# A change to a kernel

A Trainium2 kernel in raw Bass for eight cores. Each change is traced through the code before it is run; then its result is given, and at the end why.

## The inputs

From the reference program:

~~~python
kernel_name = 'mk_conv_seq_d4_conv_nchw512_r2_236206'
~~~

The reference program's inputs, by name, type and shape, before any split over the cores:

~~~text
x: float32 [8, 256, 32, 32]
L0_conv_gn_w: float32 [256]
L0_conv_gn_b: float32 [256]
L0_conv_wq: float32 [256, 256]
L0_conv_bq: float32 [256]
L0_conv_wk: float32 [256, 256]
L0_conv_bk: float32 [256]
L0_conv_wv: float32 [256, 256]
L0_conv_bv: float32 [256]
L0_conv_wp: float32 [256, 256]
L0_conv_bp: float32 [256]
L1_conv_gn_gamma: float32 [256]
L1_conv_gn_beta: float32 [256]
L1_conv_wq: float32 [256, 256]
L1_conv_bq: float32 [256]
L1_conv_wk: float32 [256, 256]
L1_conv_bk: float32 [256]
L1_conv_wv: float32 [256, 256]
L1_conv_bv: float32 [256]
L1_conv_wp: float32 [256, 256]
L1_conv_bp: float32 [256]
L2_conv_Wq: float32 [32, 256]
L2_conv_bq: float32 [32]
L2_conv_Wk: float32 [32, 256]
L2_conv_bk: float32 [32]
L2_conv_Wv: float32 [256, 256]
L2_conv_bv: float32 [256]
L2_conv_gamma: float32 [1]
L3_conv_w_proj: float32 [256, 768]
L3_conv_b_proj: float32 [768]
L3_conv_w_out: float32 [256, 256]
L3_conv_b_out: float32 [256]
~~~

## The kernel

This version passes the check below. Parts that the changes do not touch are left out, as marked.

~~~python
from contextlib import ExitStack
import concourse.bass as bass
from concourse import mybir
F32 = mybir.dt.float32
F32R = mybir.dt.float32r
ALU = mybir.AluOpType
ACT = mybir.ActivationFunctionType
AX_X = mybir.AxisListType.X
CORES = 8
P = 128
C = 256
CT = C // P
N = 1024
NT = N // P
CH = 512
NCH = N // CH
TCH = CH // P
GROUPS = 32
GN_EPS = 1e-6
D = 32
H = 8
HG = P // D
NG = H // HG
ST = 3 * D
SCALE_C = float(C) ** -0.5
SCALE_D = float(D) ** -0.5
DMA = 16
VW = C + 2
BLK = NG * NCH
STEPS3 = BLK * NT
RING3 = 3
PB3 = 5
PAIRS = HG * TCH
SINGLES = NCH * PAIRS
STEP_MAX = SINGLES // NT
LEAD = 4
MAX_FIRST = 4
PV_BANK, DEN_BANK, MAX_BANK = 3, 4, 5
MAX_BANKS = 3
SUM_AT = 4
DIVIDE_AT = 3
DIVIDE_PARTS = 4
ROWS_AT = 4
PROJ_AT = 7
STACKS = [("q", 0, (0,)), ("k", 0, (0,)), ("k", 0, (1,)), ("q", 0, (1,)), ("k", 1, (0, 1)), ("q", 1, (0, 1))]
POOL_STACK = 3
POOL_HEADS = 2
LAG = (2, 2, 3)
SMALL = {}
for _l in range(2):
    for _name in ("gn_w", "gn_b", "bq", "bk", "bv", "bp"):
# ... lines 52 to 56 left out
NS = _at
def build(nc, x, consts, small_dram, w_gn, w2, w3, out):
    ctx = ExitStack()
    with ctx:
        def sb(name, shape, dt=F32):
            return ctx.enter_context(nc.sbuf_tensor(name, shape, dt))
        def sem(name):
            return ctx.enter_context(nc.semaphore(name))
        def sems(name, n):
            return [sem(f"{name}{i}") for i in range(n)]
        banks = ctx.enter_context(nc.psum_tensor("banks", [P, 8, CH], F32))
# ... lines 68 to 72 left out
        PB = 3
# ... lines 74 to 98 left out
        def col(l, name):
            at, width = SMALL[l, name]
            return small[:, at:at + width]
# ... lines 102 to 109 left out
        stacks = [[turned[:, g, 1 - part].rearrange("p (c h) n -> p c h n", c=NCH) for part in range(2)] for g in range(NG)]
        split_at = [a[:, t, :] for a in (u_hi, u_lo) for t in range(CT)]
        split_at += [v.rearrange("p (a j) c -> p a (j c)", a=2)[:, a, :] for v in (v_hi, v_lo) for a in range(2)]
        qk3 = [[(split_at[4 * g + 2 * part], split_at[4 * g + 2 * part + 1]) for part in range(2)] for g in range(NG)]
# ... lines 114 to 121 left out
        half_max = sb("half_max", [P, 2, PAIRS, NCH])
# ... lines 123 to 145 left out
        stacked, pool_stacked, ones_placed = sems("stacked", len(STACKS)), sem("pool_stacked"), sem("ones_placed")
        first_made, first_done = sem("first_made"), sem("first_done")
        max3_made, max3_done, head_max_made, rows_made, rows_done = (sem(n) for n in ("max3_made", "max3_done", "head_max_made", "rows_made", "rows_done"))
        rows_placed = sems("rows_placed", BLK)
        ring3_full, ring3_free, pv3_made, pv3_copied = sem("ring3_full"), sem("ring3_free"), sem("pv3_made"), sem("pv3_copied")
        sum3_done, sum3_used, den3_made = sem("sum3_done"), sem("sum3_used"), sem("den3_made")
        inverted, heads_div, proj_made, out_done, stored = (sem(n) for n in ("inverted", "heads_div", "proj_made", "out_done", "stored"))
        def tile(t):
            return slice(t * P, (t + 1) * P)
        def chunk(ch):
            return slice(ch * CH, (ch + 1) * CH)
        def pair(first):
            return banks[:, first:first + 2, :].rearrange("p a n -> p (a n)")
        def value_banks(j2):
            return 4 + 2 * (j2 % 2)
        def turned_half(part, it, half):
            return turned[:, it // TCH, part, half * TCH:(half + 1) * TCH, tile(it % TCH)]
        def turn_bank(half):
            return banks[:, 4 + half, :].rearrange("p (j n) -> p j n", n=P)
        def halves_turned(it, half):
            return NCH * it + half + 1
        VW_BANK = 4
        BIAS_BANK, BIAS = 6, 8
        O_BIAS_BANK = 7
        UNITS = [("q", 0, 0), ("k", 0, 0), ("v", 0, 0), ("v", 0, 1), ("k", 0, 1), ("q", 0, 1),
                 ("q", 1, 0), ("k", 1, 0), ("v", 0, 2), ("v", 0, 3), ("k", 1, 1), ("q", 1, 1)]
        UNIT_BANKS = (0, 1, 6, 7)
        BESIDE = 2
        LATE = 1
        FIRST_BANK = 2
        START3 = [("unit", 2), ("unit", 3), ("unit", 4), ("unit", 5), ("first", 0), ("unit", 6), ("first", 1), ("unit", 7), ("first", 2),
                  ("unit", 8), ("first", 3), ("unit", 9), ("unit", 10)]
        def unit_bank(n):
            return banks[:, UNIT_BANKS[n % len(UNIT_BANKS)], :]
        def qk_before(n):
            return sum(kind != "v" for kind, _, _ in UNITS[:n])
        def unit_whole(k):
            return probs3[PB3 - 1][:, k % HG, :]
        def stack_of(kind, g, ch):
            n = [k == kind and of == g and ch in chunks for k, of, chunks in STACKS].index(True)
            return stacked[n], 3 * DMA * (HG - POOL_HEADS if n == POOL_STACK else HG)
        def unit_index(kind, g, ch):
            return UNITS.index((kind, g, ch))
        RING = []
        for _s in range(STEPS3):
            if _s % NT == ROWS_AT + 1 and _s // NT + 1 < BLK:
                RING.append(("rows", _s // NT + 1, 0))
            RING += [("score", _s, hd) for hd in range(HG)]
        def ring(*use):
            n = RING.index(use)
            return n, banks[:, RING_BANK[n], :]
        def ring_before(use):
            return max((n + 1 for n in range(use) if RING_BANK[n] == RING_BANK[use]), default=0)
        def maxima_before(s):
            return min(MAX_FIRST + (STEP_MAX + 2) * s, STEP_MAX * (s + LEAD), (BLK - 1) * SINGLES)
        def maxima_by(s):
            return range(maxima_before(s), maxima_before(s + 1))
        WIDE_FROM = min(s for s in range(STEPS3) if maxima_before(s) == (BLK - 1) * SINGLES) + 1
        four_from = RING.index(("score", WIDE_FROM, 0))
        RING_BANK = [n % RING3 if n < four_from else (MAX_BANK, 0, 1, 2)[(n - four_from) % 4] for n in range(len(RING))]
        def max_bank(c):
            return banks[:, MAX_BANK + c % MAX_BANKS, :]
        def row_bank(n):
            return (ring("rows", n, 0)[1] if n else banks[:, PV_BANK, :])[0:PAIRS, 0:P]
        def proj_bank(t):
            return banks[:, MAX_BANK + 1 + t, :]
        def rows_turned(n):
            return (ring3_full, ring("rows", n, 0)[0] + 1) if n else (rows_made, 1)
        def rows_copied(n):
            return (ring3_free, ring("rows", n, 0)[0] + 1) if n else (rows_done, 1)
        def sum_pairs(s):
            return range((s - SUM_AT) // 2, (s - SUM_AT) // 2 + 1) if s >= SUM_AT and s % 2 == 0 else range(0)
        def stack(eng, n, of_group, done):
            kind, g, chunks = STACKS[n]
            part = "qk".index(kind)
            lo_row, at = (2, 1)[part], slice(chunks[0] * CH, (chunks[-1] + 1) * CH)
            eng.wait_ge(unit_lo, qk_before(unit_index(kind, g, chunks[-1]) + 1))
            for hd in of_group:
                for r in range(3):
                    src = qk3[g][part][r == lo_row][D * hd:D * (hd + 1), at]
                    dst = stacks[g][part][D * r:D * (r + 1), chunks[0]:chunks[-1] + 1, hd, :]
                    src = src.rearrange("p (c n) -> p c n", n=CH)
                    eng.dma_start(dst.bitcast(F32), src.bitcast(F32)).then_inc(done, DMA)
        block = ctx.enter_context(nc.Block())
        @block.sync
        def _(sp):
# ... lines 232 to 239 left out
            def place_rows(n):
                sp.wait_ge(*rows_copied(n))
                dst = stacks[n // NCH][0][ST:ST + 1, n % NCH, :, :].rearrange("p h (t q) -> p (h t) q", q=P)
                sp.dma_start(dst.bitcast(F32), max_rows[n % 2].bitcast(F32)).then_inc(rows_placed[n], DMA)
            for n in range(POOL_STACK):
                stack(sp, n, range(HG), stacked[n])
# ... lines 246 to 251 left out
            for ch in range(NCH):
                for t in range(CT):
                    sp.wait_ge(out_done, CT * ch + t + 1)
                    sp.dma_start(out[:, t, chunk(ch)], xa[:, t, chunk(ch)]).then_inc(stored, DMA)
            sp.wait_ge(stored, DMA * NCH * CT)
        @block.tensor
        def _(pe):
            mm = nc.tensor.matmul
            def mm3(dst, lhs, rhs, first, last):
                for n, (i, j) in enumerate(((0, 0), (0, 1), (1, 0))):
                    ins = mm(dst, lhs[i], rhs[j], start=first and n == 0, stop=last and n == 2)
                return ins
            def halves(both, *at):
                return [b[at] for b in both]
            full = slice(0, P)
            h_both, u_both, v_both = (h_hi, h_lo), (u_hi, u_lo), (v_hi, v_lo)
            def make_u_weights(l):
                pe.wait_ge(wqk_loaded[l], DMA)
                if l:
                    pe.wait_ge(exp_done[l - 1], NT)
                for t in range(CT):
                    for m in range(CT):
                        ins = mm(banks[:, 0, t * C:(t + 1) * C], raw[:, l, 0, m, tile(t)], raw[:, l, 1, m, :], start=m == 0, stop=m == CT - 1)
                ins.then_inc(uw_made[l], 1)
            def make_v_weights(l, t):
                if t == 0:
                    pe.wait_ge(wvp_loaded[l], DMA)
                for m in range(CT):
                    mm(banks[:, VW_BANK + t, 0:C], raw[:, l, 2, m, tile(t)], raw[:, l, 3, m, :], start=m == 0, stop=m == CT - 1)
            def make_v_weights_bias(l, t):
                for m in range(CT):
                    ins = mm(banks[:, VW_BANK + t, C:VW], raw[:, l, 0, m, tile(t)], col(l, "bk")[:, m:m + 1].to_broadcast([P, VW - C]), start=m == 0, stop=m == CT - 1)
                ins.then_inc(vw_made[l], 1)
            def make_u_bias(l):
                pe.wait_ge(bq_wide_set, l + 1)
                for t in range(CT):
                    for m in range(CT):
                        mm(banks[:, BIAS_BANK, BIAS + t:BIAS + t + 1], raw[:, l, 1, m, tile(t)], col(l, "bq")[:, m:m + 1], start=m == 0, stop=m == CT - 1)
                for m in range(CT):
                    ins = mm(banks[:, BIAS_BANK, BIAS + CT:BIAS + CT + 1], bq_wide[:, l, m, :], col(l, "bk")[:, m:m + 1], start=m == 0, stop=m == CT - 1)
                ins.then_inc(u_bias_made[l], 1)
            def make_o_bias(l):
                pe.wait_ge(v_lo_done[l], 4)
                for t in range(CT):
                    for m in range(CT):
                        ins = mm(banks[:, O_BIAS_BANK, t:t + 1], raw[:, l, 3, m, tile(t)], col(l, "bv")[:, m:m + 1], start=m == 0, stop=m == CT - 1)
                ins.then_inc(o_bias_made[l], 1)
            def make_out_bias():
                pe.wait_ge(out_w_loaded, DMA)
                pe.wait_ge(v_lo_done[2], 1)
                for t in range(CT):
                    for g in range(NG):
                        ins = mm(banks[:, VW_BANK, t:t + 1], out_w[:, g, tile(t)], col(3, "b")[:, 2 * NG + g:2 * NG + g + 1], start=g == 0, stop=g == NG - 1)
                ins.then_inc(out_b_made, 1)
            def group_mean(l):
                pe.wait_ge(mv_made[l], CT)
                mm(banks[:, 6, 0:CT], gmean, mv[:, :, 0], start=True, stop=True).then_inc(gmean_made[l], 1)
            def group_variance(l):
                pe.wait_ge(gvar_in[l], 1)
                mm(banks[:, 7, 0:CT], gmean, vv[:, :], start=True, stop=True).then_inc(gvar_made[l], 1)
            def convolve_u(l, k):
                which, ch = k % 2, k // 2
# ... lines 314 to 364 left out
            def turn(l, it):
                pe.wait_ge(p_done[l], it + 1)
                for half in range(NCH):
                    if it == 0:
                        pe.wait_ge(v_lo_done[l], 3)
                    else:
                        pe.wait_ge(turned_lo[l], halves_turned(it - 1, half))
                    for j in range(TCH):
                        ins = nc.tensor.transpose(turn_bank(half)[:, j, :], probs[:, it % PB, tile(half * TCH + j)], ident)
                    ins.then_inc(turn_made[l], 1)
            def weigh(l, ch, mt, keys):
                if keys[0] == 0:
                    if ch == 0 and mt == 1 and l < 2:
                        pe.wait_ge(o_bias_done[l], 1)
                    if mt == 0:
                        pe.wait_ge(turned_lo[l], halves_turned(TCH * (ch + 1) - 1, NCH - 1))
                    if ch == 0:
                        pe.wait_ge(v_lo_done[l], NT // 2)
# ... lines 383 to 389 left out
            def attend(l):
                all_keys, early, late = range(NT), range(NT // 2), range(NT // 2, NT)
                if l < 2:
                    for k in range(4):
                        convolve_u(l, k)
                        if l == 0 and k < CT:
                            make_v_weights(0, k)
                            make_v_weights_bias(0, k)
                    convolve_values(l, 0)
                    convolve_values(l, 1)
                else:
                    convolve_u(l, 0)
                    convolve_u(l, 1)
                    convolve_values(l, 0)
                    convolve_values(l, 1)
                    convolve_u(l, 2)
                    convolve_u(l, 3)
                    make_out_bias()
                scores(l, 0)
                scores(l, 1)
                convolve_values(l, 2)
                convolve_values(l, 3)
                for it in range(2, NT):
                    scores(l, it)
                    if l < 2 and it == 2:
                        make_o_bias(l)
                    if it >= LAG[l]:
                        turn(l, it - LAG[l])
                if l < 2:
                    weigh(l, 0, 0, all_keys)
                    turn(l, NT - 2)
                else:
                    weigh(l, 0, 0, early)
                    turn(l, NT - 3)
                    weigh(l, 0, 0, late)
                    turn(l, NT - 2)
                weigh(l, 0, 1, early)
                turn(l, NT - 1)
                weigh(l, 0, 1, late)
                if l < 2:
                    weigh(l, 1, 0, all_keys)
                    weigh(l, 1, 1, all_keys)
# ... lines 432 to 448 left out
            def convolve3(n):
                kind, g, at = UNITS[n]
                dst = unit_bank(n)
                pe.wait_ge(lo_done[3], CT * ((at if kind != "v" else at // 2) + 1))
                if n == 0:
                    pe.wait_ge(w3_lo, 3)
                if BESIDE <= n < 2 * BESIDE:
                    pe.wait_ge(x_new[2], CT + 1 + n - BESIDE)
                if n >= 4:
                    if UNITS[n - 4][0] == "v":
                        pe.wait_ge(unit_hi, n - 3)
                    else:
                        pe.wait_ge(unit_full, qk_before(n - 3))
                if kind == "v":
                    for e in range(2):
                        for t in range(CT):
                            ins = mm3(dst[:, e * C:(e + 1) * C], halves(h_both, full, t, tile(2 * at + e)), halves(w_qkv3, full, 2, t), t == 0, t == CT - 1)
                else:
                    for t in range(CT):
                        ins = mm3(dst, halves(w_qkv3, full, "qk".index(kind), t, tile(g)), halves(h_both, full, t, chunk(at)), t == 0, t == CT - 1)
                ins.then_inc(unit_made, 1)
            def first_maxima(half, t):
                pe.wait_ge(unit_hi, 1 + unit_index("k", 0, half))
                if half or t:
                    pe.wait_ge(first_done, NCH * (half * TCH + t))
                for hd in range(HG):
                    rows = slice(D * hd, D * (hd + 1))
                    ins = mm(banks[:, FIRST_BANK + hd, :], qk3[0][0][0][rows, tile(t)], qk3[0][1][0][rows, chunk(half)], start=True, stop=True)
                    if hd % 2:
                        ins.then_inc(first_made, 1)
            def row_max3(c):
                n, m = 1 + c // SINGLES, c % SINGLES
                hd, t, half = m // (NCH * TCH), m // NCH % TCH, m % NCH
                g, ch = n // NCH, n % NCH
                if m == 0:
                    pe.wait_ge(*stack_of("q", g, ch))
                    pe.wait_ge(pool_stacked, 3 * POOL_HEADS * DMA)
                    for key_chunk in range(NCH):
                        pe.wait_ge(*stack_of("k", g, key_chunk))
                if c == 0:
                    pe.wait_ge(first_done, 2 * NCH * TCH)
                    pe.wait_ge(unit_hi, len(UNITS))
                    pe.wait_ge(unit_full, qk_before(len(UNITS)))
                if c >= MAX_BANKS:
                    pe.wait_ge(max3_done, c - MAX_BANKS + 1)
                mm(max_bank(c), stacks[g][0][0:ST, ch, hd, tile(t)], stacks[g][1][0:ST, half, hd, :], start=True, stop=True).then_inc(max3_made, 1)
            def turn_max3(n):
                pe.wait_ge(head_max_made, n + 1)
                if n:
                    pe.wait_ge(ring3_free, ring_before(ring("rows", n, 0)[0]))
                mm(row_bank(n), head_max[:, n, :], ident, start=True, stop=True).then_inc(rows_turned(n)[0], 1)
            def score3(s, hd):
                n = s // NT
                g, ch, jt = n // NCH, n % NCH, s % NT
                if jt == 0 and hd == 0:
                    if n == 0:
                        pe.wait_ge(unit_full, qk_before(len(UNITS)))
                        pe.wait_ge(unit_hi, len(UNITS))
                        pe.wait_ge(first_done, 2 * NCH * TCH)
                        pe.wait_ge(*stack_of("q", 0, 0))
                        for key_chunk in range(NCH):
                            pe.wait_ge(*stack_of("k", 0, key_chunk))
                    pe.wait_ge(ones_placed, g + 1)
                    pe.wait_ge(rows_placed[n], DMA)
                use, dst = ring("score", s, hd)
                before = ring_before(use)
                if before:
                    pe.wait_ge(ring3_free, before)
                if use == four_from:
                    pe.wait_ge(max3_done, (BLK - 1) * SINGLES)
                mm(dst, stacks[g][1][0:ST + 1, jt // TCH, hd, tile(jt % TCH)], stacks[g][0][0:ST + 1, ch, hd, :], start=True, stop=True).then_inc(ring3_full, 1)
            def weigh3(s):
                n, jt = s // NT, s % NT
                pe.wait_ge(ring3_free, ring("score", s, HG - 1)[0] + 1)
                if s == 0:
                    pe.wait_ge(rows_done, 1)
                if jt == 0 and n:
                    pe.wait_ge(pv3_copied, n)
                for hd in range(HG):
                    ins = mm(banks[D * hd:D * (hd + 1), PV_BANK, :], v3[:, jt, (n // NCH * HG + hd) * D:(n // NCH * HG + hd + 1) * D],
                             probs3[s % PB3][:, hd, :], start=jt == 0, stop=jt == NT - 1)
                ins.then_inc(pv3_made, 1)
            def add_denominators(s, first, last):
                for hd in range(HG):
                    ins = mm(banks[D * hd:D * (hd + 1), DEN_BANK, :], ones[:, :], probs3[s % PB3][:, hd, :], start=first, stop=last)
                return ins
            def denominators(k):
                n, at = k // (NT // 2), k % (NT // 2)
                pe.wait_ge(sum3_done, k + 1)
                if at == 0 and n:
                    pe.wait_ge(inverted, (DIVIDE_PARTS - 1) * (n - 1) + 1)
                ins = add_denominators(2 * k, at == 0, at == NT // 2 - 1)
                ins.then_inc(sum3_used, 1)
            def project(ch, t, groups):
                pe.wait_ge(heads_div, groups[-1] * NCH + ch + 1)
                if ch:
                    pe.wait_ge(out_done, t + 1)
                elif t == 0:
                    pe.wait_ge(max3_done, (BLK - 1) * SINGLES)
                for group in groups:
                    ins = mm(proj_bank(t), out_w[:, group, tile(t)], heads[:, group, chunk(ch)], start=group == 0, stop=group == NG - 1)
                if groups[-1] == NG - 1:
                    ins.then_inc(proj_made, 1)
            weigh(2, 1, 0, range(NT // 2))
            for n in range(BESIDE):
                convolve3(n)
            weigh(2, 1, 0, range(NT // 2, NT))
            first_maxima(0, 0)
            weigh(2, 1, 1, range(3))
            first_maxima(0, 1)
            weigh(2, 1, 1, range(3, 6))
            first_maxima(0, 2)
            weigh(2, 1, 1, range(6, NT))
            first_maxima(0, 3)
            for what, n in START3:
                if what == "unit":
                    convolve3(n)
                else:
                    first_maxima(1, n)
            turn_max3(0)
            for n in range(len(UNITS) - LATE, len(UNITS)):
                convolve3(n)
            for c in range(maxima_before(0)):
                row_max3(c)
            for s in range(STEPS3):
                n, jt = s // NT, s % NT
                maxima = list(maxima_by(s))
                for hd in range(HG):
                    score3(s, hd)
                    for c in maxima[hd:hd + 1]:
                        row_max3(c)
                for c in maxima[HG:]:
                    row_max3(c)
                if s:
                    weigh3(s - 1)
                for k in sum_pairs(s):
                    denominators(k)
                if jt == ROWS_AT and n + 1 < BLK:
                    turn_max3(n + 1)
                if n == BLK - 1 and jt == PROJ_AT:
                    for t in range(CT):
                        project(0, t, range(NG))
            for t in range(CT):
                project(1, t, range(1))
            denominators(STEPS3 // 2 - 2)
            add_denominators(STEPS3 - 2, False, False)
            pe.wait_ge(ring3_free, ring("score", STEPS3 - 1, HG - 1)[0] + 1)
            add_denominators(STEPS3 - 1, False, True).then_inc(den3_made, 1)
            weigh3(STEPS3 - 1)
            for t in range(CT):
                project(1, t, range(1, NG))
        @block.scalar
        def _(act):
# ... lines 602 to 605 left out
            def split_u_weights(l):
                act.wait_ge(uw_made[l], 1)
                run(u_w[0].rearrange("p t c -> p (t c)"), banks[:, 0, :], ACT.Copy).then_inc(uw_hi_done[l], 1)
            def split_v_weights(l):
                act.wait_ge(vw_made[l], CT)
                run(v_w[0][:, :, :], banks[:, VW_BANK:VW_BANK + CT, 0:VW], ACT.Copy).then_inc(vw_hi_done[l], 1)
            def normalise(l, ch):
                act.wait_ge(norm_made[l], 1)
                for t in range(CT):
                    run(h_hi[:, t, chunk(ch)], xa[:, t, chunk(ch)], ACT.Identity, bias=gn_t[:, t:t + 1], scale=gn_s[:, t:t + 1]).then_inc(hi_done[l], 1)
            def split_input(l, ch, tiles=range(CT)):
                for t in tiles:
                    act.wait_ge(x_new[l - 1], CT * ch + t + 1)
                    run(h_hi[:, t, chunk(ch)], xa[:, t, chunk(ch)], ACT.Copy).then_inc(hi_done[l], 1)
            def split_u(l, k):
                which, ch = k % 2, k // 2
                act.wait_ge(u_made[l], k + 1)
                if l < 2:
                    if k == 0:
                        act.wait_ge(u_bias_done[l], 1)
                    run(u_hi[:, which, chunk(ch)], banks[:, k, :], ACT.Identity, bias=u_b[:, l, which:which + 1]).then_inc(u_hi_done[l], 1)
                else:
                    run((q2, k2)[which][:, chunk(ch)], banks[0:ST, k, :], ACT.Identity, bias=col(2, ("bq", "bk")[which])[0:ST, :]).then_inc(u_hi_done[l], 1)
            def split_values(l, j2):
                act.wait_ge(v_made[l], j2 + 1)
                first = value_banks(j2)
                run(v_hi[:, 2 * j2:2 * j2 + 2, :], banks[:, first:first + 2, 0:C], ACT.Copy).then_inc(v_hi_done[l], 1)
            def exps(l, it):
                act.wait_ge(bias_set[l], it + 1)
                if it >= PB:
                    act.wait_ge(turn_made[l], halves_turned(it - PB, NCH - 1))
                run(probs[:, it % PB, :], pair(2 * (it % 2)), ACT.Exp, bias=bias[:, it:it + 1], scale=SCALE_C if l < 2 else 1.0,
                    accum_out=den[:, it:it + 1]).then_inc(exp_done[l], 1)
            def split_turned(l, it):
                for half in range(NCH):
                    act.wait_ge(turn_made[l], halves_turned(it, half))
                    run(turned_half(0, it, half), turn_bank(half), ACT.Copy).then_inc(turned_hi[l], 1)
            def attend(l):
                if l < 2:
                    if l:
                        split_v_weights(l)
                    for k in range(4):
                        split_u(l, k)
                        if l == 0 and k == 1:
                            split_v_weights(l)
                    split_values(l, 0)
                    split_values(l, 1)
                else:
                    split_u(l, 0)
                    split_u(l, 1)
                    split_values(l, 0)
                    split_values(l, 1)
                    split_u(l, 2)
                    split_u(l, 3)
                exps(l, 0)
                split_values(l, 2)
                exps(l, 1)
                split_values(l, 3)
                for it in range(2, NT):
                    if it > 2:
                        if it >= LAG[l]:
                            split_turned(l, it - LAG[l])
                        exps(l, it)
                    else:
                        exps(l, it)
                        if it >= LAG[l]:
                            split_turned(l, it - LAG[l])
                for it in range(NT - LAG[l], NT):
                    split_turned(l, it)
# ... lines 675 to 693 left out
            def unit_high(n):
                kind, g, at = UNITS[n]
                act.wait_ge(unit_made, n + 1)
                if kind == "v":
                    run(v3[:, 2 * at:2 * at + 2, :].rearrange("p t c -> p (t c)"), unit_bank(n), ACT.Copy).then_inc(unit_hi, 1)
                else:
                    part = "qk".index(kind)
                    run(qk3[g][part][0][:, chunk(at)], unit_bank(n), ACT.Identity, bias=col(3, "b")[:, part * NG + g:part * NG + g + 1]).then_inc(unit_hi, 1)
            def unit_entire(n):
                kind, g, at = UNITS[n]
                if kind == "v":
                    return
                part, k = "qk".index(kind), qk_before(n)
                if k >= HG:
                    act.wait_ge(unit_lo, k - HG + 1)
                run(unit_whole(k), unit_bank(n), ACT.Identity, bias=col(3, "b")[:, part * NG + g:part * NG + g + 1]).then_inc(unit_full, 1)
            def copy_rows(n):
                act.wait_ge(*rows_turned(n))
                if n >= 2:
                    act.wait_ge(rows_placed[n - 2], DMA)
                run(max_rows[n % 2], row_bank(n), ACT.Copy, scale=-1.0).then_inc(rows_copied(n)[0], 1)
# ... lines 715 to 728 left out
            def copy_heads(n):
                act.wait_ge(pv3_made, (n + 1) * NT)
                if n:
                    act.wait_ge(heads_div, n)
                run(heads_raw, banks[:, PV_BANK, :], ACT.Copy).then_inc(pv3_copied, 1)
# ... lines 734 to 760 left out
            def attend(l):
                for it in range(NT):
                    pool.wait_ge(exp_done[l], it + 1)
                    tt(rden[:, it:it + 1], den[:, it:it + 1], neg_one[:, :], ALU.pow).then_inc(rden_done[l], 1)
                    pool.wait_ge(rden_done[l], it + 1)
                    tt(probs[:, it % PB, :], probs[:, it % PB, :], rden[:, it:it + 1].to_broadcast([P, N]), ALU.mult).then_inc(p_done[l], 1)
# ... lines 767 to 774 left out
            def place_ones(g):
                pool.wait_ge(acc_made[2], CT * (g + 1))
                nc.gpsimd.memset(stacks[g][1][ST:ST + 1, :, :].bitcast(F32), 1.0).then_inc(ones_placed, 1)
                pool.wait_ge(ones_placed, g + 1)
            def unit_low(n):
                kind, g, at = UNITS[n]
                if kind == "v":
                    return
                hi, lo = qk3[g]["qk".index(kind)]
                pool.wait_ge(unit_full, qk_before(n) + 1)
                tt(lo[:, chunk(at)], unit_whole(qk_before(n)), hi[:, chunk(at)].bitcast(F32), ALU.subtract).then_inc(unit_lo, 1)
# ... lines 786 to 797 left out
            def sum_pair(k):
                pool.wait_ge(ring3_free, ring("score", 2 * k + 1, HG - 1)[0] + 1)
                pool.wait_ge(pv3_made, 2 * k + 1)
                both, other = (probs3[s % PB3].rearrange("p h n -> p (h n)") for s in (2 * k, 2 * k + 1))
                tt(both, both, other, ALU.add).then_inc(sum3_done, 1)
            def divide_heads(n):
                pool.wait_ge(inverted, (DIVIDE_PARTS - 1) * (n + 1))
                pool.wait_ge(pv3_copied, n + 1)
                tt(heads[:, n // NCH, chunk(n % NCH)], heads_raw, rden3[:, :], ALU.mult).then_inc(heads_div, 1)
# ... lines 807 to 811 left out
        def _(dve):
            tt, ts, stt = nc.vector.tensor_tensor, nc.vector.tensor_scalar, nc.vector.scalar_tensor_tensor
            links = [0]
            def link(ins):
                links[0] += 1
                ins.then_inc(chain, 1)
                dve.wait_ge(chain, links[0])
# ... lines 819 to 822 left out
            def statistics(ch, tiles=range(CT)):
                for t in tiles:
                    nc.vector.bn_stats(stats[:, t, ch, :], xa[:, t, chunk(ch)]).then_inc(stats_made, 1)
# ... lines 826 to 847 left out
            def split_normalised(l, ch):
                for t in range(CT):
                    ts(h[:, t, chunk(ch)], xa[:, t, chunk(ch)], gn_s[:, t:t + 1], gn_t[:, t:t + 1], ALU.mult, ALU.add).then_inc(h_made[l], 1)
                if l == 0 and ch == 0:
                    split_u_weights(0)
                for t in range(CT):
                    part = ch * CT + t + 1
                    dve.wait_ge(h_made[l], part)
                    dve.wait_ge(hi_done[l], part)
                    tt(h_lo[:, t, chunk(ch)], h[:, t, chunk(ch)], h_hi[:, t, chunk(ch)].bitcast(F32), ALU.subtract).then_inc(lo_done[l], 1)
            def split_input(l, ch, tiles=range(CT)):
                for t in tiles:
                    dve.wait_ge(hi_done[l], ch * CT + t + 1)
                    tt(h_lo[:, t, chunk(ch)], xa[:, t, chunk(ch)], h_hi[:, t, chunk(ch)].bitcast(F32), ALU.subtract).then_inc(lo_done[l], 1)
            def split_u_weights(l):
                dve.wait_ge(uw_hi_done[l], 1)
                tt(u_w[1].rearrange("p t c -> p (t c)"), banks[:, 0, :], u_w[0].rearrange("p t c -> p (t c)").bitcast(F32), ALU.subtract).then_inc(uw_lo_done[l], 1)
            def split_v_weights(l):
                dve.wait_ge(vw_hi_done[l], 1)
                tt(v_w[1][:, :, :], banks[:, VW_BANK:VW_BANK + CT, 0:VW], v_w[0][:, :, :].bitcast(F32), ALU.subtract).then_inc(vw_lo_done[l], 1)
            def keep_u_bias(l):
                dve.wait_ge(u_bias_made[l], 1)
                nc.vector.tensor_copy(u_b[:, l, :], banks[:, BIAS_BANK, BIAS:BIAS + CT])
                nc.vector.tensor_copy(t_b[:, l:l + 1], banks[:, BIAS_BANK, BIAS + CT:BIAS + CT + 1]).then_inc(u_bias_done[l], 1)
            def keep_o_bias(l):
                dve.wait_ge(o_bias_made[l], 1)
                tt(o_b[:, l, :], banks[:, O_BIAS_BANK, 0:CT], col(l, "bp"), ALU.add).then_inc(o_bias_done[l], 1)
            def keep_out_bias():
                dve.wait_ge(out_b_made, 1)
                tt(out_b[:, :], banks[:, VW_BANK, 0:CT], col(3, "b_out"), ALU.add).then_inc(out_b_done, 1)
            def split_u(l, k):
                which, ch = k % 2, k // 2
                dve.wait_ge(u_hi_done[l], k + 1)
                if l < 2:
                    stt(out=u_lo[:, which, chunk(ch)], in0=banks[:, k, :], scalar=u_b[:, l, which:which + 1],
                        in1=u_hi[:, which, chunk(ch)].bitcast(F32), op0=ALU.add, op1=ALU.subtract).then_inc(u_lo_done[l], 1)
                else:
                    rows = (slice(2 * D, 3 * D), slice(D, 2 * D))[which]
                    low = u_hi[rows, which, chunk(ch)]
                    stt(out=low, in0=banks[rows, k, :], scalar=col(2, ("bq", "bk")[which])[rows, :], in1=low.bitcast(F32),
                        op0=ALU.add, op1=ALU.subtract).then_inc(u_lo_done[l], 1)
            def split_values(l, j2):
                first = value_banks(j2)
                dve.wait_ge(v_hi_done[l], j2 + 1)
                if l < 2:
                    ts(t_row[:, 2 * j2:2 * j2 + 2].unsqueeze(2), banks[:, first:first + 2, C:C + 1], t_b[:, l:l + 1], None, ALU.add).then_inc(t_made[l], 1)
                tt(v_lo[:, 2 * j2:2 * j2 + 2, :], banks[:, first:first + 2, 0:C], v_hi[:, 2 * j2:2 * j2 + 2, :].bitcast(F32), ALU.subtract).then_inc(v_lo_done[l], 1)
            def row_maximum(l, it):
                at = slice(it, it + 1)
                dve.wait_ge(s_made[l], it + 1)
                link(nc.vector.tensor_reduce(row_max[:, at], pair(2 * (it % 2)), AX_X, ALU.max))
                if l < 2:
                    dve.wait_ge(t_made[l], it // 2 + 1)
                    link(tt(full_max[:, at], row_max[:, at], t_row[:, at], ALU.add))
                    stt(out=bias[:, at], in0=full_max[:, at], scalar=t_row[:, at], in1=neg_scale[:, :], op0=ALU.subtract, op1=ALU.mult).then_inc(bias_set[l], 1)
                else:
                    ts(bias[:, at], row_max[:, at], -1.0, None, ALU.mult).then_inc(bias_set[l], 1)
            def split_turned(l, it):
                for half in range(NCH):
                    dve.wait_ge(turned_hi[l], halves_turned(it, half))
                    tt(turned_half(1, it, half), turn_bank(half), turned_half(0, it, half).bitcast(F32), ALU.subtract).then_inc(turned_lo[l], 1)
            def finish(l, ch, mt):
                dve.wait_ge(acc_made[l], ch * CT + mt + 1)
                stt(out=xa[:, mt, chunk(ch)], in0=banks[:, 6 + mt, :], scalar=o_b[:, l, mt:mt + 1], in1=xa[:, mt, chunk(ch)],
                    op0=ALU.add, op1=ALU.add).then_inc(x_new[l], 1)
            def attend(l):
                if l < 2:
                    if l:
                        split_v_weights(l)
                    for k in range(4):
                        split_u(l, k)
                        if l == 0 and k == 1:
                            split_v_weights(l)
                    split_values(l, 0)
                    split_values(l, 1)
                else:
                    split_u(l, 0)
                    split_u(l, 1)
                    split_values(l, 0)
                    split_values(l, 1)
                    split_u(l, 2)
                    split_u(l, 3)
                    keep_out_bias()
                row_maximum(l, 0)
                row_maximum(l, 1)
                split_values(l, 2)
                if l < 2:
                    split_values(l, 3)
                for it in range(2, NT):
                    row_maximum(l, it)
                    if l < 2 and it == 2:
                        keep_o_bias(l)
                    if l == 2 and it == 2:
                        split_values(l, 3)
                    if it >= LAG[l]:
                        split_turned(l, it - LAG[l])
                if l == 2:
                    split_turned(l, NT - 3)
                finish(l, 0, 0)
                split_turned(l, NT - 2)
                split_turned(l, NT - 1)
                finish(l, 0, 1)
# ... lines 950 to 960 left out
            statistics(0)
            ts(o_b[:, 2, :], col(2, "bv"), col(2, "gamma"), None, ALU.mult).then_inc(ob2_done, 1)
            dve.wait_ge(w2_hi, 1)
            tt(qk_w2[1].rearrange("p a t c -> p (a t c)"), raw_qk2, qk_w2[0].rearrange("p a t c -> p (a t c)").bitcast(F32), ALU.subtract).then_inc(w2_lo, 1)
# ... lines 965 to 973 left out
            split_normalised(1, 1)
            attend(1)
            split_input(2, 0)
            for part in range(3):
                dve.wait_ge(w3_hi, part + 1)
                tt(w_qkv3[1][:, part], raw3[:, part], w_qkv3[0][:, part].bitcast(F32), ALU.subtract).then_inc(w3_lo, 1)
            finish(1, 1, 0)
            finish(1, 1, 1)
            split_input(2, 1)
            dve.wait_ge(ob2_done, 1)
            attend(2)
            split_input(3, 0)
            def row_max3(c):
                n, m = 1 + c // SINGLES, c % SINGLES
                dve.wait_ge(max3_made, c + 1)
                nc.vector.tensor_reduce(half_max[:, n % 2, m // NCH, m % NCH:m % NCH + 1], max_bank(c), AX_X, ALU.max).then_inc(max3_done, 1)
                if m == SINGLES - 1:
                    dve.wait_ge(max3_done, c + 1)
                    join_halves(n)
            def join_halves(n):
                nc.vector.tensor_reduce(head_max[:, n, :], half_max[:, n % 2, :, :], AX_X, ALU.max).then_inc(head_max_made, 1)
            def first_maxima(half, t):
                of_heads = half_max[:, 0, :, half].rearrange("p (h t) -> p h t", h=HG)
                for at in range(0, HG, 2):
                    dve.wait_ge(first_made, NCH * (half * TCH + t) + at // 2 + 1)
                    nc.vector.tensor_reduce(of_heads[:, at:at + 2, t], banks[:, FIRST_BANK + at:FIRST_BANK + at + 2, :], AX_X, ALU.max).then_inc(first_done, 1)
            def invert_denominators(n, part):
                if part == 0:
                    if n < BLK - 1:
                        dve.wait_ge(sum3_used, (n + 1) * (NT // 2))
                    else:
                        dve.wait_ge(den3_made, 1)
                    if n:
                        dve.wait_ge(heads_div, n)
                    nc.vector.transpose(rden3[:, :], banks[:, DEN_BANK, :]).then_inc(inverted, 1)
                else:
                    dve.wait_ge(inverted, (DIVIDE_PARTS - 1) * n + part)
                    if part == 1:
                        nc.vector.reciprocal(rden_turned[:, :], rden3[:, :].rearrange("p (b d) -> p b d", d=D)[:, :, 0]).then_inc(inverted, 1)
                    else:
                        nc.vector.transpose(rden3[:, :], rden_turned[:, :].unsqueeze(2).to_broadcast([P, CH // D, D])).then_inc(inverted, 1)
            def divide_last():
                n = BLK - 1
                dve.wait_ge(inverted, (DIVIDE_PARTS - 1) * BLK)
                dve.wait_ge(pv3_made, STEPS3)
                tt(heads[:, n // NCH, chunk(n % NCH)], banks[:, PV_BANK, :], rden3[:, :], ALU.mult).then_inc(heads_div, 1)
            def add_projection(ch, t):
                dve.wait_ge(proj_made, ch * CT + t + 1)
                stt(out=xa[:, t, chunk(ch)], in0=proj_bank(t), scalar=out_b[:, t:t + 1], in1=xa[:, t, chunk(ch)],
                    op0=ALU.add, op1=ALU.add).then_inc(out_done, 1)
            first_maxima(0, 0)
            finish(2, 1, 0)
            first_maxima(0, 1)
            first_maxima(0, 2)
            finish(2, 1, 1)
            dve.wait_ge(lo_done[3], CT + 1)
            split_input(3, 1, [1])
            first_maxima(0, 3)
            for t in range(TCH):
                first_maxima(1, t)
            dve.wait_ge(first_done, 2 * NCH * TCH)
            join_halves(0)
            for c in range(maxima_before(0)):
                row_max3(c)
            for s in range(STEPS3):
                n, jt = s // NT, s % NT
                maxima = list(maxima_by(s))
                for c in maxima[0:2]:
                    row_max3(c)
                if n and 0 <= jt - DIVIDE_AT < DIVIDE_PARTS - 1:
                    invert_denominators(n - 1, jt - DIVIDE_AT)
                for c in maxima[2:]:
                    row_max3(c)
            for t in range(CT):
                add_projection(0, t)
            for part in range(DIVIDE_PARTS - 1):
                invert_denominators(BLK - 1, part)
            divide_last()
            for t in range(CT):
                add_projection(1, t)
def kernel(**inputs):
    import numpy as np
    import concourse.bacc as bacc
    from concourse.bass_utils import run_bass_kernel_spmd
    inputs = {name: np.asarray(a) for name, a in inputs.items()}
    nc = bacc.Bacc("TRN2", target_bir_lowering=False, num_devices=1, dynamic_dma_scratch_size=1024)
    def tiles(w):
        return w.reshape(-1, P, w.shape[-1]).transpose(1, 0, 2)
    def columns(v):
        return v.reshape(-1, P).T
# ... lines 1064 to 1074 left out
    small += [np.tile(inputs[f"L2_conv_{name}"], P // D).reshape(P, 1) for name in ("bq", "bk")]
# ... lines 1076 to 1079 left out
    stacked = [tiles(np.tile(inputs[f"L2_conv_{name}"].T, (1, 3))).reshape(P, CT * ST) for name in ("Wq", "Wk")]
# ... lines 1081 to 1084 left out
    aps = {name: nc.dram_tensor(f"in_{name}", a.shape, F32, kind="ExternalInput").ap() for name, a in arrays.items()}
    x = nc.dram_tensor("in_x", (P, CT, N), F32, kind="ExternalInput").ap()
    out = nc.dram_tensor("out", (P, CT, N), F32, kind="ExternalOutput").ap()
# ... lines 1088 to 1093 left out
~~~

## The check

Each version is built for the chip and then run in the instruction-level simulator with its race detector on. The run must end, and the outputs must be finite and agree with the reference within bounds. A version can fail by a data race, a semaphore race, a deadlock, NaN or inf, wrong values, a read of memory that it has not written, or a refusal by the build. The simulator fills memory that was never written with NaN and refuses most reads of bytes that still belong to an earlier tile.

## Change 1, to the kernel above

~~~diff
--- before.py
+++ after.py
@@ -28,15 +28,12 @@
 VW = C + 2
 BLK = NG * NCH
 STEPS3 = BLK * NT
-RING3 = 3
 PB3 = 5
 PAIRS = HG * TCH
-SINGLES = NCH * PAIRS
-STEP_MAX = SINGLES // NT
+GROUPS3 = NCH * TCH
 LEAD = 4
-MAX_FIRST = 4
-PV_BANK, DEN_BANK, MAX_BANK = 3, 4, 5
-MAX_BANKS = 3
+PV_BANK, DEN_BANK = 3, 4
+POOL3, LATE_POOL3, PROJ_BANKS = (0, 1, 2, 5, 6, 7), (0, 1, 2, 5), (6, 7)
 SUM_AT = 4
 DIVIDE_AT = 3
 DIVIDE_PARTS = 4
@@ -186,29 +183,42 @@
             return stacked[n], 3 * DMA * (HG - POOL_HEADS if n == POOL_STACK else HG)
         def unit_index(kind, g, ch):
             return UNITS.index((kind, g, ch))
-        RING = []
-        for _s in range(STEPS3):
-            if _s % NT == ROWS_AT + 1 and _s // NT + 1 < BLK:
-                RING.append(("rows", _s // NT + 1, 0))
-            RING += [("score", _s, hd) for hd in range(HG)]
-        def ring(*use):
-            n = RING.index(use)
-            return n, banks[:, RING_BANK[n], :]
-        def ring_before(use):
-            return max((n + 1 for n in range(use) if RING_BANK[n] == RING_BANK[use]), default=0)
         def maxima_before(s):
-            return min(MAX_FIRST + (STEP_MAX + 2) * s, STEP_MAX * (s + LEAD), (BLK - 1) * SINGLES)
+            return min((3 * s + 2) // 2, s + LEAD, (BLK - 1) * GROUPS3)
         def maxima_by(s):
             return range(maxima_before(s), maxima_before(s + 1))
-        WIDE_FROM = min(s for s in range(STEPS3) if maxima_before(s) == (BLK - 1) * SINGLES) + 1
-        four_from = RING.index(("score", WIDE_FROM, 0))
-        RING_BANK = [n % RING3 if n < four_from else (MAX_BANK, 0, 1, 2)[(n - four_from) % 4] for n in range(len(RING))]
-        def max_bank(c):
-            return banks[:, MAX_BANK + c % MAX_BANKS, :]
+        def group_of(c):
+            return 1 + c // GROUPS3, c // NCH % TCH, c % NCH
+        USES, _reduced = [], 0.0
+        for _s in range(-1, STEPS3):
+            if _s % NT == ROWS_AT + 1 and 0 <= _s // NT + 1 < BLK:
+                USES.append((("rows", _s // NT + 1, 0), _s + 0.2))
+            if _s >= 0:
+                USES += [(("score", _s, hd), _s + 0.35 + 0.17 * hd) for hd in range(HG)]
+            for _c in maxima_by(_s) if _s >= 0 else range(maxima_before(0)):
+                for hd in range(HG):
+                    _reduced = max(_reduced, _s + 0.85) + 0.2
+                    USES.append((("max", _c, hd), _reduced))
+        LAST_MAX = max(n for n, (use, _) in enumerate(USES) if use[0] == "max")
+        BANK_OF, TAKEN_FROM, _free = {}, {}, {b: (-1.0, None) for b in POOL3}
+        for _n, (_use, _until) in enumerate(USES):
+            _bank = min(POOL3 if _n <= LAST_MAX else LATE_POOL3, key=lambda b: _free[b])
+            BANK_OF[_use], TAKEN_FROM[_use] = _bank, _free[_bank][1]
+            _free[_bank] = (_until, _use)
+        LAST_ON = {b: _free[b][1] for b in PROJ_BANKS}
+        RING = [use for use, _ in USES if use[0] != "max"]
+        def ring(*use):
+            return RING.index(use), banks[:, BANK_OF[use], :]
+        def use_done(use):
+            if use[0] == "max":
+                return max3_done, HG * use[1] + use[2] + 1
+            return ring3_free, RING.index(use) + 1
+        def max_bank(c, hd):
+            return banks[:, BANK_OF["max", c, hd], :]
         def row_bank(n):
             return (ring("rows", n, 0)[1] if n else banks[:, PV_BANK, :])[0:PAIRS, 0:P]
         def proj_bank(t):
-            return banks[:, MAX_BANK + 1 + t, :]
+            return banks[:, PROJ_BANKS[t], :]
         def rows_turned(n):
             return (ring3_full, ring("rows", n, 0)[0] + 1) if n else (rows_made, 1)
         def rows_copied(n):
@@ -476,26 +486,25 @@
                     ins = mm(banks[:, FIRST_BANK + hd, :], qk3[0][0][0][rows, tile(t)], qk3[0][1][0][rows, chunk(half)], start=True, stop=True)
                     if hd % 2:
                         ins.then_inc(first_made, 1)
-            def row_max3(c):
-                n, m = 1 + c // SINGLES, c % SINGLES
-                hd, t, half = m // (NCH * TCH), m // NCH % TCH, m % NCH
+            def await_bank(*use):
+                if TAKEN_FROM[use]:
+                    pe.wait_ge(*use_done(TAKEN_FROM[use]))
+            def group_maxima(c):
+                n, t, half = group_of(c)
                 g, ch = n // NCH, n % NCH
-                if m == 0:
-                    pe.wait_ge(*stack_of("q", g, ch))
-                    pe.wait_ge(pool_stacked, 3 * POOL_HEADS * DMA)
-                    for key_chunk in range(NCH):
-                        pe.wait_ge(*stack_of("k", g, key_chunk))
                 if c == 0:
                     pe.wait_ge(first_done, 2 * NCH * TCH)
                     pe.wait_ge(unit_hi, len(UNITS))
                     pe.wait_ge(unit_full, qk_before(len(UNITS)))
-                if c >= MAX_BANKS:
-                    pe.wait_ge(max3_done, c - MAX_BANKS + 1)
-                mm(max_bank(c), stacks[g][0][0:ST, ch, hd, tile(t)], stacks[g][1][0:ST, half, hd, :], start=True, stop=True).then_inc(max3_made, 1)
+                for hd in range(HG):
+                    await_bank("max", c, hd)
+                for hd in range(HG):
+                    rows = slice(D * hd, D * (hd + 1))
+                    mm(max_bank(c, hd), qk3[g][0][0][rows, tile(ch * TCH + t)], qk3[g][1][0][rows, chunk(half)], start=True, stop=True).then_inc(max3_made, 1)
             def turn_max3(n):
                 pe.wait_ge(head_max_made, n + 1)
                 if n:
-                    pe.wait_ge(ring3_free, ring_before(ring("rows", n, 0)[0]))
+                    await_bank("rows", n, 0)
                 mm(row_bank(n), head_max[:, n, :], ident, start=True, stop=True).then_inc(rows_turned(n)[0], 1)
             def score3(s, hd):
                 n = s // NT
@@ -505,18 +514,15 @@
                         pe.wait_ge(unit_full, qk_before(len(UNITS)))
                         pe.wait_ge(unit_hi, len(UNITS))
                         pe.wait_ge(first_done, 2 * NCH * TCH)
-                        pe.wait_ge(*stack_of("q", 0, 0))
-                        for key_chunk in range(NCH):
-                            pe.wait_ge(*stack_of("k", 0, key_chunk))
+                    pe.wait_ge(*stack_of("q", g, ch))
+                    if ("q", g, (ch,)) == STACKS[POOL_STACK]:
+                        pe.wait_ge(pool_stacked, 3 * POOL_HEADS * DMA)
+                    for key_chunk in range(NCH):
+                        pe.wait_ge(*stack_of("k", g, key_chunk))
                     pe.wait_ge(ones_placed, g + 1)
                     pe.wait_ge(rows_placed[n], DMA)
-                use, dst = ring("score", s, hd)
-                before = ring_before(use)
-                if before:
-                    pe.wait_ge(ring3_free, before)
-                if use == four_from:
-                    pe.wait_ge(max3_done, (BLK - 1) * SINGLES)
-                mm(dst, stacks[g][1][0:ST + 1, jt // TCH, hd, tile(jt % TCH)], stacks[g][0][0:ST + 1, ch, hd, :], start=True, stop=True).then_inc(ring3_full, 1)
+                await_bank("score", s, hd)
+                mm(ring("score", s, hd)[1], stacks[g][1][0:ST + 1, jt // TCH, hd, tile(jt % TCH)], stacks[g][0][0:ST + 1, ch, hd, :], start=True, stop=True).then_inc(ring3_full, 1)
             def weigh3(s):
                 n, jt = s // NT, s % NT
                 pe.wait_ge(ring3_free, ring("score", s, HG - 1)[0] + 1)
@@ -544,7 +550,8 @@
                 if ch:
                     pe.wait_ge(out_done, t + 1)
                 elif t == 0:
-                    pe.wait_ge(max3_done, (BLK - 1) * SINGLES)
+                    for b in PROJ_BANKS:
+                        pe.wait_ge(*use_done(LAST_ON[b]))
                 for group in groups:
                     ins = mm(proj_bank(t), out_w[:, group, tile(t)], heads[:, group, chunk(ch)], start=group == 0, stop=group == NG - 1)
                 if groups[-1] == NG - 1:
@@ -569,20 +576,17 @@
             for n in range(len(UNITS) - LATE, len(UNITS)):
                 convolve3(n)
             for c in range(maxima_before(0)):
-                row_max3(c)
+                group_maxima(c)
             for s in range(STEPS3):
                 n, jt = s // NT, s % NT
-                maxima = list(maxima_by(s))
                 for hd in range(HG):
                     score3(s, hd)
-                    for c in maxima[hd:hd + 1]:
-                        row_max3(c)
-                for c in maxima[HG:]:
-                    row_max3(c)
                 if s:
                     weigh3(s - 1)
                 for k in sum_pairs(s):
                     denominators(k)
+                for c in maxima_by(s):
+                    group_maxima(c)
                 if jt == ROWS_AT and n + 1 < BLK:
                     turn_max3(n + 1)
                 if n == BLK - 1 and jt == PROJ_AT:
@@ -983,12 +987,14 @@
             dve.wait_ge(ob2_done, 1)
             attend(2)
             split_input(3, 0)
-            def row_max3(c):
-                n, m = 1 + c // SINGLES, c % SINGLES
-                dve.wait_ge(max3_made, c + 1)
-                nc.vector.tensor_reduce(half_max[:, n % 2, m // NCH, m % NCH:m % NCH + 1], max_bank(c), AX_X, ALU.max).then_inc(max3_done, 1)
-                if m == SINGLES - 1:
-                    dve.wait_ge(max3_done, c + 1)
+            def group_maxima(c, of_group):
+                n, t, half = group_of(c)
+                for hd in of_group:
+                    at = hd * TCH + t
+                    dve.wait_ge(max3_made, HG * c + hd + 1)
+                    nc.vector.tensor_reduce(half_max[:, n % 2, at, half:half + 1], max_bank(c, hd), AX_X, ALU.max).then_inc(max3_done, 1)
+                if (c + 1) % GROUPS3 == 0 and hd == HG - 1:
+                    dve.wait_ge(max3_done, HG * (c + 1))
                     join_halves(n)
             def join_halves(n):
                 nc.vector.tensor_reduce(head_max[:, n, :], half_max[:, n % 2, :, :], AX_X, ALU.max).then_inc(head_max_made, 1)
@@ -1034,16 +1040,17 @@
             dve.wait_ge(first_done, 2 * NCH * TCH)
             join_halves(0)
             for c in range(maxima_before(0)):
-                row_max3(c)
+                group_maxima(c, range(HG))
             for s in range(STEPS3):
                 n, jt = s // NT, s % NT
-                maxima = list(maxima_by(s))
-                for c in maxima[0:2]:
-                    row_max3(c)
-                if n and 0 <= jt - DIVIDE_AT < DIVIDE_PARTS - 1:
+                dividing = n and 0 <= jt - DIVIDE_AT < DIVIDE_PARTS - 1
+                for c in maxima_by(s):
+                    group_maxima(c, range(HG // 2))
+                    if dividing and c == maxima_before(s):
+                        invert_denominators(n - 1, jt - DIVIDE_AT)
+                    group_maxima(c, range(HG // 2, HG))
+                if dividing and not maxima_by(s):
                     invert_denominators(n - 1, jt - DIVIDE_AT)
-                for c in maxima[2:]:
-                    row_max3(c)
             for t in range(CT):
                 add_projection(0, t)
             for part in range(DIVIDE_PARTS - 1):
~~~

### Trace

1. The diff, in order.
- Constants: the three-slot ring and banks 5-7 for maxima go. `POOL3` is (0,1,2,5,6,7), `LATE_POOL3` (0,1,2,5), `PROJ_BANKS` (6,7). `GROUPS3` = 2*4 = 8.
- Planner: `USES`, `BANK_OF`, `TAKEN_FROM`, `LAST_ON`, `use_done` replace `RING_BANK`.
- PE `group_maxima`: groups of four K=32 matmuls from `qk3` replace the single `row_max3` matmuls on `stacks`. The stack waits move to `score3`, and `await_bank` gates `score3` and `turn_max3`.
- PE `project` waits on the last users of banks 6 and 7. Maxima now follow `weigh3` and `denominators`.
- DVE `group_maxima` writes `half_max`, with the inversion placed between its halves.

2. Does the plan's order equal PE order? For each step `USES` lists rows (at jt 5), four scores, then maxima. PE issues scores, `weigh3`, `denominators`, maxima, and at jt 4 `turn_max3` last, which sits just before the next step's scores. At `_s` = -1, -1 % 8 = 7, so no rows entry appears, and group 0 is issued before the loop because `maxima_before(0)` = min(1, 4, 24) = 1. The orders match, so every `TAKEN_FROM` use is earlier in PE order. `RING` without maxima keeps its former sequence, so the `ring3_full` and `ring3_free` counts are unchanged.

3. Can a group wait on itself? `group_maxima` awaits all four banks before issuing a matmul, so a bank chosen twice within one group would hang. A new maximum gets `_reduced`, at least s+1.05 and 0.2 above every earlier maximum, while scores of step s reach at most s+0.86. A just-assigned bank therefore has the largest time of the six, and the next three picks go elsewhere.
- Trip 0: group 0 takes 0,1,2,5 (until 0.2 to 0.8). Scores of s=0 take 6, 7, 0, 6; the last awaits score(0,0).
- Group 1 takes 1, 7, 2, 0.
- s=1: scores take 5, 6, 1, 7; group 2 takes 5, 2, 6, 0 and group 3 takes 1, 7, 5, 2. Group 3's third use awaits max(2,0), already issued.

Four distinct banks result each time, so no group waits on itself. Ties at (-1.0, None) compare equal, with no type error.

4. Who owned a bank before its first planned use? `TAKEN_FROM` is None there. Banks 0,1,6,7 were unit banks and 2-5 first-maxima banks. Group 0, first on PE, waits `first_done` 16, `unit_hi` 12 and all of `unit_full`, which cover the printed readers. Units 2 and 3 had themselves waited on `x_new[2]` for banks 6 and 7. No old reader remains.

5. Are the reuse waits exact? A max use maps to `max3_done` >= HG*c+hd+1, and DVE increments once per reduction in order c, then hd (0,1 then 2,3). A score or rows use maps to `ring3_free` index+1. Each bank has one reader between writes, so neither a PE write against a read nor an ACT read against a DVE read meets in a bank. The Trainium skill's PSUM page says any two engines in one bank and quadrant collide; the chain separates them.

6. Do four row tiles share a bank? Rows 0, 32, 64 and 96 run at different row positions. The PSUM page forbids different row tiles writing one bank at the same time; step 3 gives distinct banks within the group, and a later writer waits for the previous reader. The operands start at the same partition, as in `first_maxima`.

7. Who writes the operands now read? `qk3[g][part][0]` is written by `unit_high`; group 0's wait on all 12 covers g=0 and g=1. The last read is group 23, at s=19. No printed write hits these planes later, but where `heads` and `heads_raw` lie is left out. Query columns: `tile(ch*TCH+t)`, at most tile 7 of 1024 columns. Keys: `chunk(half)`. Both fit.

8. Is the maximum still usable? Only hi*hi is taken, whereas the score stack adds cross terms. The value enters as the -max row, placed beside the ones, so it shifts all keys of one query alike and cancels in the division. A small difference cannot overflow the exponential.

9. `half_max` indices: at = hd*4+t, half = c % 2, slot n%2. Group 7 gives n=1, t=3, half=1; group 8 gives n=2, slot 0. At hd=3 of groups 7, 15 and 23 DVE waits `max3_done` 32, 64, 96 before `join_halves`. The read after write is closed by a semaphore.

10. Are maxima ready for their rows? `maxima_before(5)` = min(8, 9) = 8; (13) = 17; (21) = 24. `turn_max3(1)` at s=4 needs 8 groups, `turn_max3(2)` at s=12 needs 16, `turn_max3(3)` at s=20 needs 24. All are issued earlier on PE.

11. Can the moved inversion deadlock? At s=11 DVE takes two heads of group 15, then `invert_denominators(0, 0)` waits `sum3_used` 4, given by `denominators(3)` at PE s=10. At s=12 `denominators(4)` needs `inverted` 1, which follows group 15 from the end of s=11. Parts 1 and 2 follow groups 16 and 17. At s=19 part 0 follows half of group 23 and needs `denominators(7)` from s=18 and `heads_div` 1, whose inversion was done by s=13. At s=20, 21 and 27-29 `maxima_by` is empty and the separate branch runs it. No cycle shows; Pool's call order is left out.

12. Did the removed stack waits protect scores? `score3` at hd=0, jt=0 of every n now waits for its own q stack and both key chunks; n=1 matches `STACKS[3]` and adds `pool_stacked` 96. Scores are now the printed PE readers of `stacks`. The ones and rows waits remain.

13. Projection: after group 23 only 0,1,2,5 are used, so `LAST_ON` names the true last readers of 6 and 7, awaited before t=0 at s=31. Chunk 1 still waits `out_done`.

14. Weighing: no printed line leaves an access unordered, an operand illegal or a wait unmet. The riskiest new access is the K=32 matmul into a shared pool bank, closed by `pe.wait_ge(*use_done(TAKEN_FROM[use]))`. The remaining doubt is a left-out overlay on the `qk3` planes, now read until s=19, and `exp3`, left out. The forecast is a pass.

Verdict before the run: it passes the check (chance of passing: 82 in 100).

### Result

The version passed the check.

## Why change 1 passed

A near version deadlocked:

~~~text
DeadlockException: Deadlock detected!
simulate(): machine quiescent with 57 timeline(s) still parked — deadlock:
  core 0 I-135: parked on SemWait { wait: SyncWait { sync_type: semaphore, id: 242, ant_name: Some("ring3_free"), wait_mode: sem_ge_imm, wait_value: Some(21), wait_reg: None }, receive_overhead_ns: 0 }
  core 0 I-1521: parked on SemWait { wait: SyncWait { sync_type: semaphore, id: 233, ant_name: Some("max3_done"), wait_mode: sem_ge_imm, wait_value: Some(13), wait_reg: None }, receive_overhead_ns: 29 }
[cut]
~~~

From that version to this one:

~~~diff
--- before.py
+++ after.py
@@ -190,11 +190,14 @@
         def group_of(c):
             return 1 + c // GROUPS3, c // NCH % TCH, c % NCH
-        USES = [(("max", c, hd), 0.05 + 0.2 * hd) for c in range(maxima_before(0)) for hd in range(HG)]
-        for _s in range(STEPS3):
-            if _s % NT == ROWS_AT + 1 and _s // NT + 1 < BLK:
+        USES, _reduced = [], 0.0
+        for _s in range(-1, STEPS3):
+            if _s % NT == ROWS_AT + 1 and 0 <= _s // NT + 1 < BLK:
                 USES.append((("rows", _s // NT + 1, 0), _s + 0.2))
-            USES += [(("score", _s, hd), _s + 0.35 + 0.17 * hd) for hd in range(HG)]
-            for _c in maxima_by(_s):
-                USES += [(("max", _c, hd), _s + 1.05 + 0.2 * hd) for hd in range(HG)]
+            if _s >= 0:
+                USES += [(("score", _s, hd), _s + 0.35 + 0.17 * hd) for hd in range(HG)]
+            for _c in maxima_by(_s) if _s >= 0 else range(maxima_before(0)):
+                for hd in range(HG):
+                    _reduced = max(_reduced, _s + 0.85) + 0.2
+                    USES.append((("max", _c, hd), _reduced))
         LAST_MAX = max(n for n, (use, _) in enumerate(USES) if use[0] == "max")
         BANK_OF, TAKEN_FROM, _free = {}, {}, {b: (-1.0, None) for b in POOL3}
~~~

The plan could most easily break inside one group. `group_maxima` runs `await_bank("max", c, hd)` for all four heads before issuing any matmul, so a bank picked twice in a group makes PE wait for its own unissued work. `_reduced = max(_reduced, _s + 0.85) + 0.2` prevents this. Each maximum's estimated end exceeds every earlier one and every score of its step (at most s+0.86), so with six banks the four picks differ. Group 3 takes 1, 7, 5, 2.

The near version gave both groups of one step the same ends, `_s + 1.05 + 0.2 * hd`. Replayed at s=1, group 2 takes 0, 7, 1, 5. Group 3 takes 6 (until 2.05), 2 and 0, then 6 again, since (2.05, ("max", 3, 0)) is now smallest. `use_done` turns that into `max3_done` >= 4*3+0+1 = 13, the value I-1521 is parked on. That reduction needs group 3's first matmul, which stands behind the wait.

`ring3_free` 21 is likely SP's `place_rows(1)`, whose ring entry is index 20: a consequence. The message names neither engine. The rule, that a queue cannot pass a wait which only its later instruction satisfies, follows from the code; the message confirms the count.

The trace in hindsight. The forecast was right. Step 3 decided it: it asked whether a group can wait on itself and closed that with the growing `_reduced`. Its picks recount correctly: 6, 7, 0, 6, then 1, 7, 2, 0, then 5, 6, 1, 7, then 5, 2, 6, 0 and 1, 7, 5, 2. 

Step 14 ranked the shared-bank matmul as riskiest, while the near version broke at the bank choice that step 3 tested. Step 7 left the overlay on the `qk3` planes open, step 11 Pool's call order, and step 14 `exp3`, all in left-out lines. The pass settles these for the simulator. Chip behaviour, including the row tiles of step 6, is not run.

To carry over. Where a group waits for all its banks before its first issue, replay the bank choice for a step with two groups, and check that no bank's last user belongs to the same group.
